# A change to a kernel

A Trainium2 kernel in raw Bass. Each change is traced through the code before it is run; then its result is given, and at the end why.

## The inputs

From the reference program:

~~~python
kernel_name = 'mk_cond_resid_d4_seqx_r4_e90b1c'
~~~

The reference program's inputs, by name, type and shape:

~~~text
x: float32 [128, 64, 1024]
itok_B_8_3872: int32 [128]
itok_B_0_15: int32 [128]
itok_B_6_15: int32 [128]
itok_B_0_2: int32 [128]
L0_cond_log_dt: float32 [64]
L0_cond_C: float32 [64, 64, 2]
L0_cond_log_A_real: float32 [64, 64]
L0_cond_A_imag: float32 [64, 64]
L0_cond_D: float32 [64]
L1_cond_weights: float32 [16, 64, 64]
L2_cond_base_weight: float32 [1024, 1024]
L2_cond_base_bias: float32 [1024]
L2_cond_lora_A_w: float32 [32, 16, 1024]
L2_cond_lora_B_w: float32 [32, 1024, 16]
L3_cond_W: float32 [1024, 1024]
L3_cond_lora_A: float32 [5, 1024, 32]
L3_cond_lora_B_w: float32 [1024, 32]
~~~

## The kernel

This version passes the check below. Parts that the changes do not touch are left out, as marked.

~~~python
import math
import concourse.bass as bass
from concourse import mybir
F32, F32R = mybir.dt.float32, mybir.dt.float32r
I32, I16, U16 = mybir.dt.int32, mybir.dt.int16, mybir.dt.uint16
ALU = mybir.AluOpType
ACT = mybir.ActivationFunctionType
B, C, T = 128, 64, 1024
N = 64
P = 128
K8 = T // P
S1 = 16
# ... lines 13 to 15 left out
G = 32
HB = T // 2
# ... lines 18 to 34 left out
M1, M2, M5, M4 = range(4)
M6, M7, M3 = range(3)
def program(nc, x, xt_in, steps, cond, adapter, labeler, log_dt, ssm_c, log_a_real, a_imag, ssm_d,
            mix_w, w2, bias2, lora2_a, lora2_b, w3, lora3_a, lora3_b, out):
    base = (nc.sbuf_base + 63) // 64 * 64
    def at(name, shape, dtype, offset):
        size = math.prod(shape[1:]) * mybir.dt.size(dtype)
        assert base + offset + size <= LAYOUT_END, (name, base + offset + size)
        return nc.alloc_sbuf_tensor_at(name, shape, dtype, offset=base + offset), (offset + size + 31) // 32 * 32
    def f(ap):
        return ap.bitcast(F32)
# ... lines 46 to 50 left out
    def plain(i, half, m):
        start = 8 * WIDE + (half * 3 + m) * HB
        return weights[:, i, start:start + HB]
    def quadrant(i, half, m):
        return wide(i, half, m)[:, 0:HB]
    raw_m5, raw_m4, raw_m6, raw_m7 = [], [], [], []
    for i in range(4):
        for raws, start in ((raw_m5, (4 + M5) * WIDE), (raw_m4, (4 + M4) * WIDE),
                            (raw_m6, 8 * WIDE + (3 + M6) * HB), (raw_m7, 8 * WIDE + (3 + M7) * HB)):
            raws.append(at(f"raw{start}_{i}", [P, HB], F32, o_w[i] + 4 * start)[0])
    ident, o = at("ident", [P, P], F32, o_fixed)
    index, o = at("index", [1, 3 * B], I32, o)
    mix, o_mask = at("mix", [P, S1, C], F32, o)
    b3t, _ = at("b3t", [P, T], F32, o)
# ... lines 65 to 77 left out
    b2raw3, o = at("b2raw3", [P, K8, P], F32, o)
# ... lines 79 to 97 left out
    par = nat("par", 4 * 2 * N)
# ... lines 99 to 101 left out
    p2, o = [None] * K8, o_w[1]
    for i in (1, 5):
        p2[i], o = at(f"p2_{i}", [P, K8, P], F32, o)
    o_c = o + AR // P * 4 * T
    for i in (0, 4, 3, 7):
        p2[i], o = at(f"p2_{i}", [P, K8, P], F32, o)
# ... lines 108 to 111 left out
    for i in (2, 6):
        p2[i], o = at(f"p2_{i}", [P, K8, P], F32, o)
    b2raw, o_b2 = at("b2raw", [P, K8, 3 * P], F32, o)
    b2_out, o = at("b2_out", [P, 2, T], F32R, o_b2)
    lora3_out, _ = at("lora3_out", [P, L3N, K8, R3], F32, o_b2)
# ... lines 117 to 124 left out
    kern, _ = at("kern", [G, C, G], F32, o_fac_t)
    assert o <= o_fixed
    p2_late, o = [], o_fac_w
    for i in (3, 7):
        t, o = at(f"p2_late{i}", [P, K8, P], F32, o)
        p2_late.append(t)
# ... lines 131 to 139 left out
    for i in range(2):
        for name, to, shape, dtype in (
                ("ut", ut, [P, 2, K8, P], F32R), ("dt", dt, [P, 2, 2, P], F32R),
                ("toep", toep, [P, 2, TOEP + TFOLD], F32R), ("tri", tri, [P, P], F32)):
            t, o = at(f"{name}{i}", shape, dtype, o)
            to.append(t)
        if i == 0:
            udiff, o = at("udiff", [P, 2, P], F32, o)
            P3_PART = 4
            xt[1], o = at("xt1", [P, K8, P], F32, o)
            lags_first, _ = at("lags_first", [P, T], F32, o)
            yo[0], o = at("yo0", [P, T], F32, o)
            assert o <= o_x + P3_PART * 8 * T
    lags[1], o_lags2 = at("lags1", [P, T], F32, o)
    lags[2], o = at("lags2", [P, T], F32, o_lags2)
    xt[2], o = at("xt2", [P, K8, P], F32, o)
# ... lines 156 to 162 stand in the diff
    o = o_x
    def place(name, shape, dtype=F32):
        nonlocal o
        t, o = at(name, shape, dtype, o)
        return t
    xa11, xs1, xa12, xa22 = (place(n, [P, 2, K4, P], F32R) for n in ("xa11", "xs1", "xa12", "xa22"))
    o_sums = o
    xs2, xs4, xs3 = (place(n, [P, 2, K4, P], F32R) for n in ("xs2", "xs4", "xs3"))
    s2, s4, s3 = (at(n, [P, K4, P], F32, o_sums + 4 * T * i + 2 * T)[0] for i, n in enumerate(("s2", "s4", "s3")))
    a11, a21, a22, a12, s1 = (place(n, [P, K4, P]) for n in ("a11", "a21", "a22", "a12", "s1"))
    def both(name, shape, dtype=F32):
        return [place(f"{name}{v}", shape, dtype) for v in range(2)]
    y_out = both("y_out", [P, T])
    stack = [place("stack0", [P, 2, T], F32R), None]
    tab3, x_nat, x1_in, tab2 = [None] * 2, [None] * 2, [None] * 2, [None] * 2
    stack[1], _ = at("stack1", [P, 2, T], F32R, o_last)
# ... lines 179 to 186 left out
    assert o == o_last
# ... lines 188 to 190 left out
    assert o <= o_rest
    x1_in[0], o = at("x1_in0", [P, T], F32, o_rest)
    m_gath = both("m_gath", [P, P])
    hrow = both("hrow", [P, P])
    x_nat[1], o = at("x_nat1", [P, T], F32, o_rest + 4 * T + 4 * TFOLD)
    tab2[0], o = at("tab2_0", [P, 2, K8, R2], F32, o)
    late_first, _ = at("late_first", [P, 4, HB], U16, o_x + 8 * T)
    psum = nc.alloc_psum_tensor("ps", [P, 4 * T], F32)
    ps = [psum[:, i * T:(i + 1) * T] for i in range(4)]
    kern_d = nc.dram_tensor("kern_d", [C, T + P], F32).ap()
    x1_d = nc.dram_tensor("x1_d", [B, C, T], F32).ap()
    b2_d = nc.dram_tensor("b2_d", [A2N, R2, 2, T], F32).ap()
    c_d = nc.dram_tensor("c_d", [AR + 1, LR], F32).ap()
    b3_d = nc.dram_tensor("b3_d", [R3, 2, T], F32).ap()
    row_d = nc.dram_tensor("row_d", [2, T], F32).ap()
# ... lines 206 to 219 stand in the diff
        return J[name] + 1
    def freed(name):
        return J[name] + 1 if J[name] < J["par"] else J[name]
    SMALL, LATER = 3, 7
    CONSTS = 7 + 12 + 2
    sem = nc.alloc_semaphore
    in_small, in_later, in_b2, in_b2_3, in_a3, in_b3, in_mix = (
        sem(f"in_{n}") for n in ("small", "later", "b2", "b2_3", "a3", "b3", "mix"))
    in_w3 = [sem(f"in_w3_{i}") for i in range(K8)]
    in_w2 = [sem(f"in_w2_{i}") for i in range(K8)]
    in_late = [sem(f"in_late{i}") for i in range(2)]
    consts = sem("consts")
    chain = sem("chain")
    pchain = sem("pchain")
    base_ready = sem("base_ready")
# ... lines 235 to 240 left out
    w3_ready, p2_first, p2_ready = sem("w3_ready"), sem("p2_first"), sem("p2_ready")
    job_done, p3_hi, p3_lo = sem("job_done"), sem("p3_hi"), sem("p3_lo")
    job_free = sem("job_free")
    d_hi, d_raw = sem("d_hi"), sem("d_raw")
    staged_hi, staged_lo = sem("staged_hi"), sem("staged_lo")
# ... lines 246 to 248 left out
    b2_hi, b2_stored = sem("b2_hi"), sem("b2_stored")
# ... lines 250 to 268 left out
    b2_rows = b2_d.rearrange("a r h t -> (a r) h t")
# ... lines 270 to 318 left out
    def products_of(v):
        return ((M1, 0), (M2, 1)) if v == 0 else ((M5, 0), (M4, 1))
    def ids(eng, n, v, base_of):
        limit = A2N if base_of == B else L3N
        return [eng.value_load(index[0:1, bass.ds(4 * n + 2 * v + base_of + b, 1)], min_val=0, max_val=limit - 1) for b in range(2)]
# ... lines 324 to 331 left out
    def load_stack(eng, v, a):
        for b in range(2):
            row = b * (R2 + R3)
            eng.dma_start(f(stack[v][row:row + R2]), b2_d[bass.ds(a[b], 1)].squeeze(0)).then_inc(stack_landed[v], 16)
            eng.dma_start(f(stack[v][KS + row:KS + row + R2, 0]),
                          b2_d[bass.ds(a[b], 1), :, 0, :].squeeze(0)).then_inc(stack_landed[v], 16)
    def h_high(act, n, v):
# ... lines 339 to 341 left out
        for m, part_of in products_of(v):
            for to, of in zip(h_table(0, m), tables(v, part_of)):
                ins = nc.scalar.activation(to, of, ACT.Copy)
# ... lines 345 to 357 left out
    with nc.Block() as block:
        @block.sync
        def _(sp):
            for to, of in ((logs[:, 0:N], log_a_real), (logs[:, N:N + 1], log_dt.unsqueeze(1)), (aim[:], a_imag)):
                sp.dma_start(to, of).then_inc(in_small, 16)
            def load_p2(to, i, landed):
                sp.dma_start(to[:], w2[i]).then_inc(landed, 16)
            for i in range(K8):
                sp.dma_start(w3_raw[:, i], w3[i]).then_inc(in_w3[i], 16)
                if i == 0:
                    load_p2(p2[0], 0, in_w2[0])
                if i == 2:
                    sp.wait_ge(consts, 7)
                    sp.dma_start(kern_d[:, T:T + P], zero[:]).then_inc(kern_stored, 16)
            for i in BLOCKS[1:]:
                load_p2(p2[i], i, in_w2[i])
            sp.dma_start(a3raw[:], lora3_a).then_inc(in_a3, 16)
            sp.dma_start(b2raw[:], lora2_b[:, :, 0:3 * P]).then_inc(in_b2, 16)
# ... lines 376 to 382 stand in the diff
            sp.dma_start(b3t[B3_ROWS], lora3_b).then_inc(in_b3, 16)
            sp.wait_ge(job_free, freed("c"))
            sp.dma_start(c_d[0:AR].rearrange("(m p) n -> p m n", p=P), c_out[:]).then_inc(c_stored, 16)
            sp.dma_start(c_d[AR:AR + 1], c_row[:]).then_inc(c_stored, 16)
            sp.wait_ge(factors, 1)
            for v in range(2):
                load_p2(p2_late[v], (3, 7)[v], in_late[v])
            sp.wait_ge(split_const, 4)
            sp.dma_start(row_d.unsqueeze(0), f(b2_out[0:1])).then_inc(const_stored, 16)
            sp.dma_start(b3_d, f(b2_out[B3_ROWS])).then_inc(const_stored, 16)
            for half in range(2):
                sp.dma_start(mix[C * half:C * half + C], mix_w.rearrange("s c d -> c s d")).then_inc(in_mix, 16)
            sp.wait_ge(kern_ready, 1)
            sp.dma_start(kern_d[:, 0:T].rearrange("h (q r) -> q h r", q=G), kern[:]).then_inc(kern_stored, 16)
# ... lines 397 to 401 left out
                ready(sp, tri_ready, h - BUFS + 1)
                ready(sp, toep_lo, h - BUFS + 1)
                sp.dma_start(lags_of(k, u)[:], toep_view[bass.ds(h, 1), :, :].squeeze(0)).then_inc(lags_in[u % BUFS], 16)
            def store_y(k, u):
                sp.wait_ge(y_front, UNROLL * k + u + 1)
                sp.wait_ge(y_back, UNROLL * k + u + 1)
                sp.dma_start(x1_d[:, bass.ds(UNROLL * k + u, 1), :].squeeze(1), yo[u % 2][:]).then_inc(x1_stored[u % 2], 16)
            sp.wait_ge(kern_stored, 32)
            sp.wait_ge(staged_lo, len(STAGED))
            load_lags(0, 0)
            load_x(0, 0)
            sp.wait_ge(p3_part, 1)
            load_lags(0, 1)
            load_x(0, 1)
# ... lines 416 to 423 stand in the diff
                    load_lags(k + (u + AHEAD) // UNROLL, (u + AHEAD) % UNROLL)
                    load_x(k + (u + AHEAD) // UNROLL, (u + AHEAD) % UNROLL)
                store_y(k, u)
            for u in range(UNROLL):
                channel(0, u)
            with sp.Fori(1, GROUPS - 1) as k:
                for u in range(UNROLL):
                    channel(k, u)
            for u in range(UNROLL - 3):
                channel(GROUPS - 1, u, loads=False)
            sp.wait_ge(c_stored, 32)
            sp.wait_ge(const_stored, 32)
            sp.wait_ge(a3_stored, 16)
            sp.wait_ge(toep_lo, C - 2)
# ... lines 438 to 453 left out
        def _(pool):
# ... lines 455 to 484 left out
            def stage_low(n):
                pool.wait_ge(staged_hi, n + 1)
                tt(staged[n % 2][:, 1], STAGED[n][1][:], f(staged[n % 2][:, 0]), ALU.subtract).then_inc(staged_lo, 1)
            def p2_identity(to, i, landed):
                pool.wait_ge(landed, 16)
                tt(to[:, i, :], to[:, i, :], ident[:], ALU.add).then_inc(p2_ready, 1)
            for i in BLOCKS[1:]:
                p2_identity(p2[i], i, in_w2[i])
                if i == 1:
                    pool.wait_ge(staged_lo, 1)
                    stage_low(1)
            def across(j):
                return part[:, j, :].unsqueeze(2).to_broadcast([P, C, G])
            def steps_of(j):
                return grid[:, j, :].unsqueeze(1).to_broadcast([P, C, G])
            stage_low(2)
            stage_low(3)
            pool.wait_ge(part_ready, 1)
            pool.wait_ge(bias_ready, 1)
            pool.wait_ge(p3_lo, K8)
            tt(fac_v[:], across(1), steps_of(0), ALU.mult).then_inc(fac_turns, 1)
            tt(fac_t[:], across(0), steps_of(0), ALU.mult).then_inc(fac_decay, 1)
            pool.wait_ge(fac_arg, 2)
            tt(fac_v[:], across(1), steps_of(1), ALU.mult).then_inc(fac_turns, 1)
# ... lines 509 to 515 stand in the diff
                        link(tt(mix[rows], mix[rows], ident[rows, C * half:C * half + C].unsqueeze(1).to_broadcast([C, S1, C]),
                                ALU.add))
                    for v in range(2):
                        p2_identity(p2_late[v], (3, 7)[v], in_late[v])
        @block.scalar
        def _(act):
            copy = nc.scalar.activation
            def trig(to, scale, bias):
                nc.scalar.activation(to, to, ACT.Sin, scale=scale, bias=bias).then_inc(fac_sin, 1)
            for to, of in ((cri[:], ssm_c.rearrange("h n c -> h (n c)")), (steps_all[:], steps.unsqueeze(0).to_broadcast([P, B])),
                           (dcol[:], ssm_d.unsqueeze(0).to_broadcast([G, C])),
                           (bias_col[:], bias2),
                           (index[:, 0:B], cond.unsqueeze(0)), (index[:, B:2 * B], adapter.unsqueeze(0)),
                           (index[:, 2 * B:3 * B], labeler.unsqueeze(0))):
                act.dma_start(to, of).then_inc(in_later, 16)
            def stage_high(n):
                name, of = STAGED[n]
                if name == "b2_3":
                    act.wait_ge(in_b2_3, 16)
                elif name[0] == "b":
                    act.wait_ge(in_b2, 16)
# ... lines 537 to 560 stand in the diff
            for i in range(K8):
                act.wait_ge(w3_ready, i + 1)
                copy(p3[:, i, 0, :], w3_raw[:, i], ACT.Copy).then_inc(p3_hi, 1)
                if i == 0:
                    stage_high(0)
            stage_high(1)
            act.wait_ge(trig_in, 1)
            nc.scalar.activation(sin1[:], frac[:], ACT.Sin, scale=TWO_PI).then_inc(trig_out, 1)
            nc.scalar.activation(sinh[:], frac[:], ACT.Sin, scale=TWO_PI / 2).then_inc(trig_out, 1)
            stage_high(2)
            stage_high(3)
            act.wait_ge(kern_stored, 16)
            act.wait_ge(part_ready, 1)
            lower_high(0)
            upper_high(0)
            act.wait_ge(fac_decay, 1)
            nc.scalar.activation(fac_t[:], fac_t[:], ACT.Exp).then_inc(fac_exp, 1)
            stage_high(4)
            act.wait_ge(fac_arg, 1)
            trig(fac_u[:], -TWO_PI, phase[:, 3:4])
            act.wait_ge(fac_arg, 2)
            trig(fac_w[:], -TWO_PI, phase[:, 4:5])
            act.wait_ge(a3_stored, 16)
            b2_high(0, b2_out)
            stage_high(5)
            act.wait_ge(b2_stored, 16)
            b2_high(1, b2_out)
            act.wait_ge(fac_decay, 2)
            nc.scalar.activation(fac_t[:], fac_t[:], ACT.Exp).then_inc(fac_exp, 1)
            act.wait_ge(fac_arg, 3)
            trig(fac_w[:], -TWO_PI, phase[:, 5:6])
# ... lines 592 to 615 stand in the diff
                ready(act, conv_done, h - 1)
                copy(ut[u % 2][:, 0, 0:SPLIT], xt[u % BUFS][:, 0:SPLIT], ACT.Copy).then_inc(ut_hi, 1)
                act.wait_ge(lags_in[u % BUFS], count_in(k, u) + 16)
                copy(toep[u % 2][:, 0, 0:TOEP], lags_of(k, u)[:, :T - TOEP - 1:-1], ACT.Copy)
                act.wait_ge(fold_ready, h + 1)
                copy(toep[u % 2][:, 0, TOEP:], fold[:, ::-1], ACT.Copy).then_inc(toep_hi, 1)
                act.wait_ge(diff_ready, h + 1)
                copy(dt[u % 2][:, 0], udiff[:], ACT.Copy).then_inc(dt_hi, 1)
                copy(tri[u % 2][:], lags_of(k, u)[:, :T - P - 1:-1], ACT.Copy).then_inc(tri_ready, 1)
            def front(k, u):
                h = UNROLL * k + u
                act.wait_ge(half_done, h + 1)
                ready(act, y_back, h)
                copy(shared_in[:], ps[1][:, (u % 2) * HB:(u % 2) * HB + QT], ACT.Copy).then_inc(shared_out, 1)
                ready(act, x1_stored[u % 2], count_in(k, u, 2))
                if isinstance(k, int) and k == u == 0:
                    act.wait_ge(toep_lo, 2)
                    act.wait_ge(tri_ready, 2)
                copy(yo[u % 2][:, 0:HB], ps[2 + u % 2][:, 0:HB], ACT.Copy).then_inc(y_front, 1)
            def channel(k, u, ahead=True):
                if ahead:
                    split_high(k + (u + 1) // UNROLL, (u + 1) % UNROLL)
# ... lines 638 to 647 stand in the diff
            for u in range(UNROLL):
                if u == UNROLL - 1:
                    for v in range(2):
                        h_high(act, 0, v)
                channel(GROUPS - 1, u, ahead=u < UNROLL - 1)
        @block.vector
        def _(dve):
            count = [0]
            def link(ins):
                count[0] += 1
                ins.then_inc(chain, 1)
                dve.wait_ge(chain, count[0])
            tt, ts, stt = nc.vector.tensor_tensor, nc.vector.tensor_scalar, nc.vector.scalar_tensor_tensor
            def w3_identity(i):
                dve.wait_ge(in_w3[i], 16)
# ... lines 663 to 667 left out
            def triangle():
# ... lines 669 to 671 left out
                tt(p2[0][:, 0, :], p2[0][:, 0, :], ident[:], ALU.add).then_inc(p2_first, 1)
# ... lines 673 to 675 left out
                tt(staged[0][:, 1], p2[0][:], f(staged[0][:, 0]), ALU.subtract).then_inc(staged_lo, 1)
# ... lines 677 to 728 left out
            p4 = par[:].rearrange("h (j d n) -> h j d n", j=4, d=2)
# ... lines 730 to 749 left out
                        link(ts(b3t[:], w3_raw[:, c, :], bias_col[:, c:c + 1], None, ALU.mult))
                    else:
                        ins = stt(b3t[:], w3_raw[:, c, :], bias_col[:, c:c + 1], b3t[:], ALU.mult, ALU.add)
                        if c < K8 - 1:
                            link(ins)
                        else:
                            ins.then_inc(bias_ready, 1)
            def reduced(to, of, j):
                link(ts(to, of, phase[:, j:j + 1], ROUND, ALU.add, ALU.add))
                stt(to, to, ROUND, of, ALU.subtract, ALU.subtract).then_inc(fac_arg, 1)
            def lower_low(i):
                t = target(f"d{i}")
                dve.wait_ge(job_done, done(f"d{i}"))
                nc.vector.tensor_copy(raw_m7[i][:], t[:, HB:T]).then_inc(d_raw, 1)
                dve.wait_ge(d_hi, 7 * i + 1)
# ... lines 765 to 782 stand in the diff
                                                      (plain(i, 1, M7), raw_m7[i][:], plain(i, 0, M7)),
                                                      (quadrant(i, 1, M4), raw_m4[i][:], quadrant(i, 0, M4)))):
                    if n not in which:
                        continue
                    dve.wait_ge(d_hi, 7 * i + 4 + n)
                    if n == 3:
                        dve.wait_ge(d_raw, 4 * i + 4)
                    tt(low, raw, f(high), ALU.subtract)
            def b2_low(m, to):
                dve.wait_ge(b2_hi, m + 1)
                tt(to[:, 1], target(f"b2_{m}"), f(to[:, 0]), ALU.subtract).then_inc(job_free, 1)
            dve.wait_ge(w3_ready, K8)
            bias_products(0, 2)
            dve.wait_ge(job_done, done("par"))
            t = target("par")
# ... lines 798 to 801 left out
            upper_low(0)
# ... lines 803 to 810 left out
            dve.wait_ge(staged_lo, 4)
            tt(staged[0][:, 1], STAGED[4][1], f(staged[0][:, 0]), ALU.subtract).then_inc(staged_lo, 1)
            dve.wait_ge(job_done, done("a3a"))
            for h in range(2):
                nc.vector.tensor_copy(lora3_out[:, :, 3 * h:3 * h + 3, :].rearrange("p l c r -> p c l r"),
                                      target("a3a")[:, h * HB:h * HB + 3 * LR].rearrange("p (c l r) -> p c l r", c=3, l=L3N)
                                      ).then_inc(chain if h == 0 else job_free, 1)
            count[0] += 1
            dve.wait_ge(job_done, done("a3b"))
            nc.vector.tensor_copy(lora3_out[:, :, 6:8, :].rearrange("p l c r -> p c l r"),
                                  target("a3b")[:, 0:2 * LR].rearrange("p (c l r) -> p c l r", c=2, l=L3N)).then_inc(job_free, 1)
            dve.wait_ge(fac_sin, 1)
            link(tt(fac_u[:], fac_u[:], across(2), ALU.mult))
            dve.wait_ge(fac_sin, 2)
            link(tt(fac_w[:], fac_w[:], across(3), ALU.mult))
            b2_low(0, b2_out)
            link(tt(fac_u[:], fac_u[:], fac_w[:], ALU.add))
            dve.wait_ge(fac_exp, 1)
            tt(fac_u[:], fac_u[:], fac_t[:], ALU.mult).then_inc(fac_sum, 1)
            dve.wait_ge(fac_sum, 1)
            tt(fac_t[:], across(0), steps_of(1), ALU.mult).then_inc(fac_decay, 1)
            dve.wait_ge(fac_turns, 2)
            reduced(fac_w[:], fac_v[:], 2)
            b2_low(1, b2_out)
            dve.wait_ge(fac_exp, 2)
# ... lines 836 to 841 stand in the diff
            link(nc.vector.tensor_copy(c_out[:, 3], t[:, HB:HB + LR]))
            nc.vector.tensor_copy(c_row[:], t[0:1, HB + LR:HB + 2 * LR]).then_inc(job_free, 1)
            dve.wait_ge(job_done, done("row"))
            nc.vector.tensor_copy(b3t[0:1], target("row")[0:1, :]).then_inc(job_free, 1)
            dve.wait_ge(in_b3, 16)
# ... lines 847 to 860 stand in the diff
            for i in range(2):
                dve.wait_ge(job_done, done(f"k{i}"))
                nc.vector.tensor_copy(kern[:, i * C // 2:(i + 1) * C // 2, :],
                                      target(f"k{i}")[0:G, :].rearrange("q (h r) -> q h r", r=G)).then_inc(job_free, 1)
            dve.wait_ge(job_free, freed("k1"))
# ... lines 866 to 880 stand in the diff
                tt(fold[:], lags_of(k, u)[:, 0:TFOLD], lags_of(k, u)[:, QT:QT + TFOLD], ALU.add).then_inc(fold_ready, 1)
                dve.wait_ge(x_in[u % BUFS], count_in(k, u) + 16)
                ready(dve, dt_lo, UNROLL * k + u)
                raw = xt[u % BUFS]
                tt(udiff[:], raw[:, 0:2], raw[:, 2:4], ALU.subtract).then_inc(diff_ready, 1)
            def split_low(k, u):
                h = UNROLL * k + u
                dve.wait_ge(ut_hi, h + 1)
                tt(ut[u % 2][:, 1, 0:SPLIT], xt[u % BUFS][:, 0:SPLIT], f(ut[u % 2][:, 0, 0:SPLIT]), ALU.subtract).then_inc(ut_lo, 1)
                dve.wait_ge(toep_hi, h + 1)
                tt(toep[u % 2][:, 1, 0:TOEP], lags_of(k, u)[:, :T - TOEP - 1:-1], f(toep[u % 2][:, 0, 0:TOEP]), ALU.subtract)
                dve.wait_ge(fold_ready, h + 1)
                tt(toep[u % 2][:, 1, TOEP:], fold[:, ::-1], f(toep[u % 2][:, 0, TOEP:]), ALU.subtract).then_inc(toep_lo, 1)
                dve.wait_ge(dt_hi, h + 1)
                tt(dt[u % 2][:, 1], udiff[:], f(dt[u % 2][:, 0]), ALU.subtract).then_inc(dt_lo, 1)
            def back(k, u):
                h = UNROLL * k + u
                y, to = ps[2 + u % 2], yo[u % 2]
                dve.wait_ge(conv_done, h + 1)
                dve.wait_ge(y_front, h + 1)
                tt(to[:, HB:HB + QT], y[:, HB:HB + QT], shared_in[:], ALU.add)
                tt(to[:, HB + QT:T], y[:, HB + QT:T], shared_in[:], ALU.subtract).then_inc(y_back, 1)
            def channel(k, u, ahead=2):
                if ahead > 0:
                    split_low(k + (u + 1) // UNROLL, (u + 1) % UNROLL)
                if ahead > 1:
                    sums(k + (u + 2) // UNROLL, (u + 2) % UNROLL)
                back(k, u)
            dve.wait_ge(p3_part, 1)
# ... lines 910 to 920 stand in the diff
            for u in range(UNROLL - 1):
                channel(GROUPS - 1, u, ahead=UNROLL - 1 - u)
            difference(dve, 0)
            dve.wait_ge(conv_done, C - 1)
            for v in range(2):
                for q in range(4):
                    nc.vector.tensor_scalar(late_first[:, 2 * v + q // 2, q % 2 * QT:q % 2 * QT + QT], ramp[:], float(q * QT),
                                            lens_cols[:, v:v + 1], ALU.add, ALU.is_ge).then_inc(masked, 1)
            h_low(dve, 0, 0)
            back(GROUPS - 1, UNROLL - 1)
            h_low(dve, 0, 1)
        @block.tensor
        def _(pe):
            mm = nc.tensor.matmul
            PASSES = ((0, 0), (0, 1), (1, 0))
            def job(name):
                j, to = J[name], ORDER[J[name]][1]
                users = [n for n, t in ORDER[:j] if t == to]
                if users and users[-1] == "par":
                    pe.wait_ge(part_ready, 1)
                elif users:
                    pe.wait_ge(job_free, freed(users[-1]))
                return ps[to]
# ... lines 944 to 947 left out
            stages = [n for n, _ in STAGED]
            def split_job(name):
                n = stages.index(name)
                t = job(name)
                pe.wait_ge(staged_lo, n + 1)
# ... lines 953 to 958 left out
                ins.then_inc(job_done, 1)
# ... lines 960 to 966 left out
            for c in range(K8):
                pe.wait_ge(p3_lo, c + 1)
                pe.wait_ge(staged_lo, 1)
                ins = chunk_of(target("d0"), 0, c)
            ins.then_inc(job_done, 1)
            def parameters():
                t = job("par")
                pe.wait_ge(base_ready, 1)
                pe.wait_ge(in_later, 16 * LATER)
                for q in range(4):
                    ins = nc.tensor.transpose(t[:, HB + q * C:HB + (q + 1) * C], par[:, q * 2 * N:(q + 1) * 2 * N], ident[0:C, 0:C])
                ins.then_inc(job_done, 1)
            split_job("d4")
            pe.wait_ge(p2_first, 1)
            pe.wait_ge(p2_ready, K8 - 1)
            pe.wait_ge(in_a3, 16)
            for name, first, end in (("a3a", 0, 6), ("a3b", 6, 8)):
                t = job(name)
                for i in range(first, end):
                    n = i - first
                    start = n // 3 * HB + n % 3 * LR
                    ins = over_chunks(t[:, start:start + LR], lambda c: p2[i][:, c, :], lambda c: a3raw[:, c, :])
# ... lines 989 to 995 stand in the diff
            for m in range(4):
                start = m // 3 * HB + m % 3 * LR
                over_chunks(t[:, start:start + LR], lambda c: b2raw3[:, c, :] if m == 3 else b2raw[:, c, m * P:(m + 1) * P],
                            lambda c: a3raw[:, c, :])
            over_chunks(t[0:1, HB + LR:HB + 2 * LR], lambda c: bias_col[:, c:c + 1], lambda c: a3raw[:, c, :]).then_inc(job_done, 1)
            t = job("row")
            pe.wait_ge(bias_ready, 1)
            for half in range(2):
                cols = slice(half * HB, (half + 1) * HB)
                ins = mm(t[0:1, cols], ones[:], b3t[:, cols], start=True, stop=True)
            ins.then_inc(job_done, 1)
            for name in ("d1", "d5"):
                split_job(name)
            pe.wait_ge(factors, 1)
            for q in range(2):
                t = job(f"k{q}")
                for h in range(C // 2):
# ... lines 1013 to 1019 stand in the diff
                pe.wait_ge(toep_lo, h + 1)
                pe.wait_ge(dt_lo, h + 1)
                ready(pe, y_front, h - 1)
                y, xs, ds, tp = ps[2 + u % 2], ut[u % 2], dt[u % 2], toep[u % 2]
                shared = ps[1][:, (u % 2) * HB:(u % 2) * HB + QT]
                for i in range(2):
                    for a, b in PASSES:
                        at_col = HB - i * P
                        mm(shared, ds[:, a, i, :], tp[:, b, at_col:at_col + QT],
                           start=i == a == b == 0, stop=i == a == 1)
                pe.wait_ge(ut_lo, h + 1)
                pe.wait_ge(tri_ready, h + 1)
                for half in range(2):
                    if half == 1:
                        ready(pe, y_back, h - 1)
                    for i in range(half_t - 1):
                        for a, b in PASSES:
                            mm(y[:, half * HB + i * P:(half + 1) * HB], xs[:, a, half * half_t + i, :], tp[:, b, 0:HB - i * P],
                               start=i == a == b == 0, stop=False)
                    ins = mm(y[:, (half + 1) * HB - P:(half + 1) * HB], xt[u % BUFS][:, (half + 1) * half_t - 1, :], tri[u % 2][:],
                             start=False, stop=half == 0)
                    if half == 0:
                        ins.then_inc(half_done, 1)
                for i in range(half_t):
                    to = HB if i >= 2 else HB + QT
                    at_col = TOEP + HB - i * P - P
                    for a, b in PASSES:
# ... lines 1047 to 1061 stand in the diff
                for u in range(UNROLL):
                    convolve(k, u)
    with nc.Block() as block:
        @block.sync
        def _(sp):
            def load_x1(n, v):
                sp.dma_start(x1_in[v][:], x1_rows[bass.ds(2 * n + v, 1)].squeeze(0)).then_inc(x1_landed[v], 16)
            def load_x(n, v):
                sp.dma_start(x_nat[v][:], x_rows[bass.ds(2 * n + v, 1)].squeeze(0)).then_inc(x_landed[v], 16)
            def load_c(v, a, l):
                for b in range(2):
                    rows = slice(b * (R2 + R3), b * (R2 + R3) + R2)
                    cols = bass.ds(l[b] * R3, R3)
                    sp.dma_start(c_gath[v][rows, H3], c_adapters[bass.ds(a[b], 1), :, cols].squeeze(0)).then_inc(c_landed[v], 16)
                    sp.dma_start(c_gath[v][KS + b:KS + b + 1, H3], c_d[AR:AR + 1, cols]).then_inc(c_landed[v], 16)
# ... lines 1077 to 1113 left out
        def _(pool):
# ... lines 1115 to 1117 left out
            def gather(n, v):
                for b in range(2):
                    s = pool.value_load(index[0:1, bass.ds(4 * n + 2 * v + b, 1)], min_val=0, max_val=S1 - 1)
# ... lines 1121 to 1139 left out
        def _(act):
            copy = nc.scalar.activation
            def take(n, q, raw, operand=None, bank=MIX_BANK):
                mixing = acc[:, bank, :].rearrange("p (i m) -> p i m", i=K4)
                act.wait_ge(mixed, 4 * n + q + 1)
                ins = copy(raw[:], mixing, ACT.Copy)
                if operand is not None:
                    ins = copy(operand[:, 0], mixing, ACT.Copy)
                ins.then_inc(quarter_read, 1)
            def s1_high(n):
                act.wait_ge(s1_raw, n + 1)
                copy(xs1[:, 0], s1[:], ACT.Copy).then_inc(s1_hi, 1)
# ... lines 1152 to 1158 left out
            def pair(n, last_one):
                act.wait_ge(s_raw, 3 * n + 1)
                copy(xs2[:, 0], s2[:], ACT.Copy).then_inc(s_hi, 1)
                act.wait_ge(s_raw, 3 * n + 2)
                copy(xs4[:, 0], s4[:], ACT.Copy).then_inc(s_hi, 1)
                act.wait_ge(m1_done, n + 1)
                ready(act, y_stored[0], 16 * n)
                copy(halves(y_out[0][:, 0:HB]), of_s, ACT.Copy).then_inc(m1_copied, 1)
                act.wait_ge(s_raw, 3 * n + 3)
                copy(xs3[:, 0], s3[:], ACT.Copy).then_inc(s_hi, 1)
                act.wait_ge(m5_done, n + 1)
                ready(act, y_stored[1], 16 * n)
                copy(halves(y_out[1][:, HB:T]), of_v, ACT.Copy).then_inc(m5_copied, 1)
# ... lines 1172 to 1175 left out
                copy(halves(y_out[0][:, 0:HB]), of_s, ACT.Copy).then_inc(y11_copied, 1)
# ... lines 1177 to 1205 left out
        def _(dve):
# ... lines 1207 to 1324 left out
        def _(pe):
# ... lines 1326 to 1354 left out
            def plain_product(operand, m, bank, chunks, opens):
                for i in chunks:
                    for a, b in PASSES:
                        ins = mm(acc[:, bank], operand[:, a, i, :], plain(i, b, m), start=opens and i == a == b == 0,
# ... lines 1359 to 1374 left out
            def pair(n, last_one):
# ... lines 1376 to 1382 left out
                wide_product(xs1, M5, V_LEFT, V_RIGHT, ALL, True).then_inc(m5_done, 1)
                pe.wait_ge(a12_lo, n + 1)
                pe.wait_ge(m1_copied, n + 1)
                wide_product(xa12, M2, S_LEFT, S_RIGHT, ALL, False).then_inc(m2_done, 1)
                pe.wait_ge(a22_lo, n + 1)
                pe.wait_ge(m5_copied, n + 1)
                wide_product(xa22, M4, V_LEFT, V_RIGHT, FRONT, False)
                turn(n, 0)
                wide_product(xa22, M4, V_LEFT, V_RIGHT, BACK, False).then_inc(m4_done, 1)
# ... lines 1392 to 1396 left out
                plain_product(xs2, M6, P_BANK, FRONT, True)
                turn(n, 1)
                plain_product(xs2, M6, P_BANK, BACK, False).then_inc(m6_done, 1)
# ... lines 1400 to 1409 left out
                plain_product(xs4, M3, Q_BANK, ALL, True)
# ... lines 1411 to 1414 left out
                plain_product(xs3, M7, P_BANK, ALL, False).then_inc(m7_done, 1)
# ... lines 1416 to 1460 left out
~~~

## The check

Each version is built for the chip and then run in the instruction-level simulator with its race detector on. The run must end, and the outputs must be finite and agree with the reference within bounds. A version can fail by a data race, a semaphore race, a deadlock, NaN or inf, wrong values, a read of memory that it has not written, or a refusal by the build. The simulator fills memory that was never written with NaN and refuses most reads of bytes that still belong to an earlier tile. The race detector takes semaphore waits and drains, with what follows from them, as order. Queue order serves between TensorE's matmuls and transposes, except in the row-tile case below; on another engine it does not order a compute instruction's write after an earlier compute instruction's read, whatever the distance. It also counts as data races, when nothing orders them, two engines on one PSUM bank and 32-partition quadrant, reads included; two matmuls from different row tiles of one tiling mode into one bank and quadrant; and two Pool instructions in which different Q7 cores both read or both write the same 16 partitions, the cores being counted from each operand's start partition. A wait on an engine's compute instruction covers its earlier compute instructions. Most reads of SBUF or PSUM bytes last written under another tensor's name are refused, padding included.

## Change 1, to the kernel above

~~~diff
--- before.py
+++ after.py
@@ -156,7 +156,6 @@
     shared_in, o = at("shared_in", [P, QT], F32, o)
     yo[1], o = at("yo1", [P, T], F32, o)
     o_last = o
-    b2_last, _ = at("b2_last", [P, 2, T], F32R, o_last)
     lags[3], o = at("lags3", [P, T], F32, o)
     xt[3], o = at("xt3", [P, K8, P], F32, o)
     assert o <= o_rest
@@ -206,14 +205,14 @@
     a2_d = lora2_a
     a3_d = nc.dram_tensor("a3_d", [L3N, P, K8 * R3], F32).ap()
     ORDER = [
-        ("d0", 0), ("d4", 3), ("par", 1), ("a3a", 2), ("a3b", 1), ("b2_0", 0), ("b2_1", 3), ("b2_2", 2),
-        ("c", 1), ("row", 0), ("d1", 3), ("d5", 2), ("k0", 1), ("k1", 0),
-        ("d2", 3), ("d6", 2), ("d3", 1), ("d7", 2), ("b2_3", 0)]
+        ("d0", 0), ("d4", 3), ("par", 1), ("a3a", 2), ("a3b", 1), ("b2_0", 0), ("b2_1", 3), ("b2_2", 2), ("b2_3", 0),
+        ("c", 1), ("row", 3), ("d1", 2), ("d5", 0), ("k0", 1), ("k1", 3),
+        ("d2", 2), ("d6", 3), ("d3", 1), ("d7", 0)]
     J = {name: j for j, (name, _) in enumerate(ORDER)}
     JOBS = len(ORDER)
     BLOCKS = (0, 4, 1, 5, 2, 6, 3, 7)
     STAGED = [("d0", p2[0]), ("d4", p2[4])] + [(f"b2_{m}", b2raw[:, :, m * P:(m + 1) * P]) for m in range(3)] + [
-        ("d1", p2[1]), ("d5", p2[5]), ("d2", p2[2]), ("d6", p2[6]), ("d3", p2_late[0]), ("d7", p2_late[1]), ("b2_3", b2raw3)]
+        ("b2_3", b2raw3), ("d1", p2[1]), ("d5", p2[5]), ("d2", p2[2]), ("d6", p2[6]), ("d3", p2_late[0]), ("d7", p2_late[1])]
     def target(name):
         return ps[ORDER[J[name]][1]]
     def done(name):
@@ -376,7 +375,7 @@
             sp.dma_start(b2raw3[:], lora2_b[:, :, 3 * P:AR]).then_inc(in_b2_3, 16)
             sp.wait_ge(job_free, freed("a3b"))
             sp.dma_start(a3_d.rearrange("l p n -> p l n"), lora3_out[:].rearrange("p l c r -> p l (c r)")).then_inc(a3_stored, 16)
-            for m in range(3):
+            for m in range(4):
                 sp.wait_ge(job_free, freed(f"b2_{m}"))
                 sp.dma_start(b2_rows[m * P:(m + 1) * P], f(b2_out[:])).then_inc(b2_stored, 16)
             sp.wait_ge(job_done, done("row"))
@@ -416,8 +415,6 @@
             sp.wait_ge(job_done, JOBS)
             load_lags(0, 2)
             load_x(0, 2)
-            sp.wait_ge(job_free, freed("b2_3"))
-            sp.dma_start(b2_rows[3 * P:4 * P], f(b2_last[:])).then_inc(b2_stored, 16)
             sp.wait_ge(b2_stored, 16 * (AR // P))
             def channel(k, u, loads=True):
                 if loads or u < UNROLL - AHEAD:
@@ -509,7 +506,7 @@
             pool.wait_ge(staged_lo, 5)
             for n in range(5, len(STAGED)):
                 stage_low(n)
-                if n == 6:
+                if n == 8:
                     pool.wait_ge(in_mix, 32)
                     for half in range(2):
                         rows = slice(C * half, C * half + C)
@@ -537,24 +534,30 @@
                 elif n == 0:
                     act.wait_ge(p2_first, 1)
                 else:
-                    act.wait_ge(p2_ready, (0, 1, 0, 0, 0, 2, 3, 4, 5, 8, 9)[n])
+                    act.wait_ge(p2_ready, (0, 1, 0, 0, 0, 0, 2, 3, 4, 5, 8, 9)[n])
                 if n >= 2:
                     act.wait_ge(job_done, done(STAGED[n - 2][0]))
                 copy(staged[n % 2][:, 0], of[:], ACT.Copy).then_inc(staged_hi, 1)
             def lower_high(i):
                 act.wait_ge(job_done, done(f"d{i}"))
                 copy(quadrant(i, 0, M1), target(f"d{i}")[:, 0:HB], ACT.Copy).then_inc(d_hi, 1)
-            def upper_high(i):
+            def upper_high(i, which=range(6)):
                 t = target(f"d{i + 4}")
-                act.wait_ge(job_done, done(f"d{i + 4}"))
-                copy(quadrant(i, 0, M2), t[:, 0:HB], ACT.Copy).then_inc(d_hi, 1)
-                act.wait_ge(d_raw, 4 * i + 3)
-                copy(plain(i, 0, M3), t[:, HB:T], ACT.Copy).then_inc(d_hi, 1)
-                copy(quadrant(i, 0, M5), raw_m5[i][:], ACT.Copy).then_inc(d_hi, 1)
-                copy(plain(i, 0, M6), raw_m6[i][:], ACT.Copy).then_inc(d_hi, 1)
-                copy(plain(i, 0, M7), raw_m7[i][:], ACT.Copy).then_inc(d_hi, 1)
-                act.wait_ge(d_raw, 4 * i + 4)
-                copy(quadrant(i, 0, M4), raw_m4[i][:], ACT.Copy).then_inc(d_hi, 1)
+                if 0 in which:
+                    act.wait_ge(job_done, done(f"d{i + 4}"))
+                    copy(quadrant(i, 0, M2), t[:, 0:HB], ACT.Copy).then_inc(d_hi, 1)
+                if 1 in which:
+                    act.wait_ge(d_raw, 4 * i + 3)
+                    copy(plain(i, 0, M3), t[:, HB:T], ACT.Copy).then_inc(d_hi, 1)
+                if 2 in which:
+                    copy(quadrant(i, 0, M5), raw_m5[i][:], ACT.Copy).then_inc(d_hi, 1)
+                if 3 in which:
+                    copy(plain(i, 0, M6), raw_m6[i][:], ACT.Copy).then_inc(d_hi, 1)
+                if 4 in which:
+                    copy(plain(i, 0, M7), raw_m7[i][:], ACT.Copy).then_inc(d_hi, 1)
+                if 5 in which:
+                    act.wait_ge(d_raw, 4 * i + 4)
+                    copy(quadrant(i, 0, M4), raw_m4[i][:], ACT.Copy).then_inc(d_hi, 1)
             def b2_high(m, to):
                 act.wait_ge(job_done, done(f"b2_{m}"))
                 copy(to[:, 0], target(f"b2_{m}"), ACT.Copy).then_inc(b2_hi, 1)
@@ -592,24 +595,25 @@
             act.wait_ge(b2_stored, 32)
             b2_high(2, b2_out)
             stage_high(6)
-            act.wait_ge(staged_lo, 7)
+            act.wait_ge(b2_stored, 48)
+            b2_high(3, b2_out)
+            stage_high(7)
+            act.wait_ge(staged_lo, 8)
             act.wait_ge(c_stored, 32)
             lower_high(1)
-            stage_high(7)
+            stage_high(8)
             upper_high(1)
-            stage_high(8)
-            act.wait_ge(staged_lo, 9)
-            act.wait_ge(b2_stored, 48)
+            stage_high(9)
+            act.wait_ge(staged_lo, 10)
+            act.wait_ge(b2_stored, 64)
             act.wait_ge(const_stored, 32)
             lower_high(2)
-            stage_high(9)
+            stage_high(10)
             upper_high(2)
-            stage_high(10)
-            act.wait_ge(staged_lo, 11)
+            stage_high(11)
+            act.wait_ge(staged_lo, 12)
             act.wait_ge(kern_stored, 32)
             lower_high(3)
-            stage_high(11)
-            upper_high(3)
             def split_high(k, u):
                 h = UNROLL * k + u
                 act.wait_ge(x_in[u % BUFS], count_in(k, u) + 16)
@@ -638,10 +642,10 @@
                 front(k, u)
             act.wait_ge(p3_part, 1)
             split_high(0, 0)
-            b2_high(3, b2_last)
             act.wait_ge(job_done, JOBS)
             for u in range(UNROLL):
                 channel(0, u)
+                upper_high(3, (u - 1,))
             with act.Fori(1, GROUPS - 1) as k:
                 for u in range(UNROLL):
                     channel(k, u)
@@ -765,18 +769,23 @@
                 tt(quadrant(i, 1, M1), t[:, 0:HB], f(quadrant(i, 0, M1)), ALU.subtract)
                 dve.wait_ge(d_raw, 4 * i + 1)
                 tt(raw_m5[i][:], raw_m7[i][:], t[:, 0:HB], ALU.subtract).then_inc(job_free, 1)
-            def upper_low(i):
+            def upper_low(i, which=range(5)):
                 t = target(f"d{i + 4}")
-                dve.wait_ge(job_done, done(f"d{i + 4}"))
-                dve.wait_ge(job_free, freed(f"d{i}"))
-                tt(raw_m6[i][:], t[:, HB:T], raw_m5[i][:], ALU.subtract).then_inc(d_raw, 1)
-                tt(raw_m7[i][:], t[:, HB:T], raw_m7[i][:], ALU.subtract).then_inc(d_raw, 1)
-                dve.wait_ge(d_raw, 4 * i + 3)
-                dve.wait_ge(d_hi, 7 * i + 2)
-                tt(raw_m4[i][:], t[:, 0:HB], raw_m6[i][:], ALU.subtract).then_inc(d_raw, 1)
-                tt(quadrant(i, 1, M2), t[:, 0:HB], f(quadrant(i, 0, M2)), ALU.subtract)
-                dve.wait_ge(d_hi, 7 * i + 3)
-                tt(plain(i, 1, M3), t[:, HB:T], f(plain(i, 0, M3)), ALU.subtract).then_inc(job_free, 1)
+                if 0 in which:
+                    dve.wait_ge(job_done, done(f"d{i + 4}"))
+                    dve.wait_ge(job_free, freed(f"d{i}"))
+                    tt(raw_m6[i][:], t[:, HB:T], raw_m5[i][:], ALU.subtract).then_inc(d_raw, 1)
+                if 1 in which:
+                    tt(raw_m7[i][:], t[:, HB:T], raw_m7[i][:], ALU.subtract).then_inc(d_raw, 1)
+                if 2 in which:
+                    dve.wait_ge(d_raw, 4 * i + 3)
+                    dve.wait_ge(d_hi, 7 * i + 2)
+                    tt(raw_m4[i][:], t[:, 0:HB], raw_m6[i][:], ALU.subtract).then_inc(d_raw, 1)
+                if 3 in which:
+                    tt(quadrant(i, 1, M2), t[:, 0:HB], f(quadrant(i, 0, M2)), ALU.subtract)
+                if 4 in which:
+                    dve.wait_ge(d_hi, 7 * i + 3)
+                    tt(plain(i, 1, M3), t[:, HB:T], f(plain(i, 0, M3)), ALU.subtract).then_inc(job_free, 1)
             def sums_low(i, which=range(4)):
                 for n, (low, raw, high) in enumerate(((quadrant(i, 1, M5), raw_m5[i][:], quadrant(i, 0, M5)),
                                                       (plain(i, 1, M6), raw_m6[i][:], plain(i, 0, M6)),
@@ -836,6 +845,7 @@
             dve.wait_ge(fac_sin, 3)
             tt(fac_v[:], fac_w[:], fac_t[:], ALU.mult).then_inc(factors, 1)
             b2_low(2, b2_out)
+            b2_low(3, b2_out)
             t = target("c")
             dve.wait_ge(job_done, done("c"))
             link(nc.vector.tensor_copy(c_out[:, 0:3], t[:, 0:3 * LR].rearrange("p (m n) -> p m n", m=3)))
@@ -847,14 +857,14 @@
             ts(b3t[B3_ROWS], b3t[B3_ROWS], 0.5, None, ALU.mult).then_inc(b3_scaled, 1)
             dve.wait_ge(b3_scaled, 1)
             dve.wait_ge(job_free, freed("row"))
-            dve.wait_ge(b2_stored, 48)
+            dve.wait_ge(b2_stored, 64)
             for rows in (slice(0, 1), B3_ROWS):
                 nc.vector.tensor_copy(b2_out[rows, 0], b3t[rows]).then_inc(split_const, 1)
             dve.wait_ge(split_const, 2)
             for rows in (slice(0, 1), B3_ROWS):
                 tt(b2_out[rows, 1], b3t[rows], f(b2_out[rows, 0]), ALU.subtract).then_inc(split_const, 1)
             sums_low(0)
-            dve.wait_ge(staged_lo, 7)
+            dve.wait_ge(staged_lo, 8)
             dve.wait_ge(c_stored, 32)
             lower_low(1)
             upper_low(1)
@@ -866,15 +876,14 @@
             link(ts(dcol[:], dcol[:], 1.0, last[:], ALU.add, ALU.mult))
             tt(kern[:, :, G - 1], kern[:, :, G - 1], dcol[:], ALU.add).then_inc(kern_ready, 1)
             sums_low(1)
-            dve.wait_ge(staged_lo, 9)
+            dve.wait_ge(staged_lo, 10)
             dve.wait_ge(const_stored, 32)
             lower_low(2)
             upper_low(2)
             sums_low(2)
-            dve.wait_ge(staged_lo, 11)
+            dve.wait_ge(staged_lo, 12)
             dve.wait_ge(kern_stored, 32)
             lower_low(3)
-            upper_low(3)
             def sums(k, u):
                 dve.wait_ge(lags_in[u % BUFS], count_in(k, u) + 16)
                 ready(dve, toep_lo, UNROLL * k + u)
@@ -910,11 +919,10 @@
             sums(0, 0)
             split_low(0, 0)
             sums(0, 1)
-            b2_low(3, b2_last)
             for u in range(UNROLL):
                 channel(0, u)
-                if 1 <= u <= 4:
-                    sums_low(3, (u - 1,))
+                upper_low(3, ((0,), (1,), (2, 3), (4,), (), (), (), ())[u])
+                sums_low(3, (u - 4,))
             with dve.Fori(1, GROUPS - 1) as k:
                 for u in range(UNROLL):
                     channel(k, u)
@@ -989,7 +997,7 @@
                     if i == 3:
                         parameters()
                 ins.then_inc(job_done, 1)
-            for m in range(3):
+            for m in range(4):
                 split_job(f"b2_{m}")
             t = job("c")
             pe.wait_ge(in_b2_3, 16)
@@ -1013,7 +1021,7 @@
                     c = q * C // 2 + h
                     ins = mm(t[0:G, h * G:(h + 1) * G], fac_u[:, c, :], fac_v[:, c, :], start=True, stop=True)
                 ins.then_inc(job_done, 1)
-            for name in ("d2", "d6", "d3", "d7"):
+            for name in ("d2", "d6", "d3"):
                 split_job(name)
             def convolve(k, u):
                 h = UNROLL * k + u
@@ -1047,15 +1055,15 @@
                         ins = mm(y[:, to:to + QT], xs[:, a, i, :], tp[:, b, at_col:at_col + QT],
                                  start=False, stop=i == half_t - 1 and a == 1)
                 ins.then_inc(conv_done, 1)
-            t = job("b2_3")
-            n = stages.index("b2_3")
+            t = job("d7")
+            n = stages.index("d7")
             pe.wait_ge(staged_lo, n + 1)
             for c in range(K8):
                 ins = chunk_of(t, n, c)
                 if c == P3_PART - 1:
                     ins.then_inc(p3_part, 1)
             ins.then_inc(job_done, 1)
-            pe.wait_ge(job_free, freed("d7"))
+            pe.wait_ge(job_free, freed("d3"))
             for u in range(UNROLL):
                 convolve(0, u)
             with pe.Fori(1, GROUPS) as k:
~~~

### Trace

1. Hunks in order.
- `b2_last` is removed.
- ORDER moves `b2_3` to J=8. New indices and targets: c 9 (ps1), row 10 (ps3), d1 11 (ps2), d5 12 (ps0), k0 13 (ps1), k1 14 (ps3), d2 15 (ps2), d6 16 (ps3), d3 17 (ps1), d7 18 (ps0).
- STAGED: b2_3 is n=5, d1 6, d5 7, d2 8, d6 9, d3 10, d7 11.
- SP stores four b2 blocks from `b2_out`; the late store goes.
- Pool's mix and `p2_late` identities move to n==8.
- The `p2_ready` table gains one entry.
- `upper_high` and `upper_low` are split by `which`.
- ACT and DVE gain `b2_high(3)`/`b2_low(3)`; `staged_lo` counts rise by one, `b2_stored` to 64.
- `upper_high(3)`, `upper_low(3)`, `sums_low(3)` are spread over channels u=0..7.
- PE runs `b2_3` early, `d7` last, then waits `freed("d3")`.

2. Counting `job_free`. `freed` gives J+1 below J["par"]=2 and J above it: a3a 3, a3b 4, b2_0..b2_3 5..8, c 9, row 10, d1 11, d5 12, k0 13, k1 14, d2 15, d6 16, d3 17, d7 18. All printed increments are on DVE. Printed order after a3b: `b2_low` 0, 1, 2, 3, c_row, row, `lower_low(1)`, `upper_low(1)`, k0, k1, `lower_low(2)`, `upper_low(2)`, `lower_low(3)`, then `upper_low(3,(4,))` at u=3. That gives 5 to 18, matching ORDER.

3. PSUM reuse. b2_3 waits freed(b2_0)=5, c 4, row freed(b2_1)=6, d1 7, d5 8, k0 9, k1 10, d2 11, d6 14, d3 13, d7 freed(d5)=12. Each freeing DVE instruction follows a wait on ACT's read: `b2_hi`, `d_hi 7i+1` or `d_hi 7i+3`. `convolve` writes ps1, ps2, ps3 after `job_free` 17, which covers d2 (15), d6 (16), d3 (17). The printed `convolve` never touches ps0, so d7 may be read there during the channels.

4. Do ACT and DVE meet on a bank of ps0? The Trainium skill, "PSUM — Partial Sum Buffer", counts two engines on one bank and quadrant as a collision even for reads. Bank 0:HB: ACT `which=0` (d_hi 23 = 7·3+2), and DVE 2 and 3 follow `d_hi, 7 * i + 2`. Bank HB:T: DVE 0 and 1 (d_raw 14, 15), ACT 1 waits `d_raw` 15, DVE 4 waits `d_hi` 24. Both banks alternate under waits.

5. `b2_out` reuse. ACT `b2_high(3)` follows `b2_stored, 48`; DVE `b2_low(3)` follows `b2_hi` 4; SP stores after 8; DVE rewrites after 64. Stores are serial, since each needs a free that needs the earlier store. Could they deadlock? `b2_low(3)` needs job b2_3, which needs `staged_lo` 6 from Pool `stage_low(5)`, behind `fac_arg, 2` and `staged_lo, 5`. DVE passes both earlier, and ACT's `stage_high(5)` precedes. `done("c")` is waited after `b2_low(3)`, as PE orders them.

6. `p2_ready` table. Pool order over BLOCKS[1:]: 4→1, 1→2, 5→3, 2→4, 6→5, 3→6, 7→7, late 8, 9. Entries n=6..11 are 2, 3, 4, 5, 8, 9, which fit. n=5 takes the `in_b2_3` branch. `stage_high(10)` needs 8, produced after `stage_low(8)` and `in_mix`. SP issues mix after `split_const` 4, which follows `b2_stored` 64 and `in_b3`, itself behind done("row")=11. None of these needs n≥8. `stage_high(7)` needs done(b2_3), `stage_high(8)` done(d1), and PE's d1 needs only `staged_lo` 7 and free 7.

7. Overwriting `p2` through `weights`. `p2` starts at `o_w[1]`: blocks 1, 5 lie in weights[1]. Writers of weights[1] wait `staged_lo` 8 (d5 is n=7), of weights[2] 10 (d6 is n=9), of weights[3] 12 (d7 is n=11). Each is the last block's n+1. Pool reads `b2raw3` at n=5, covered by all three. ACT waits `b2_stored` 64 before `lower_high(2)`; DVE passes 64 earlier.

8. Tail before the loop. ACT: `stage_high(11)` needs done(d6)=17; `staged_lo` 12; `lower_high(3)` needs done(d3)=18, giving d_hi 22. PE d7 needs `staged_lo` 12 and free 12, then `p3_part` and done 19. DVE `lower_low(3)` gives d_raw 13, waits d_hi 22, frees 17. PE can then convolve. ACT's `split_high(0,0)` and DVE's `split_low(0,0)` follow `p3_part`.

9. Interleaving; the tuple has 8 entries, so UNROLL=8 is implied.
- ACT after channel u: u=0 none (`-1`), u=1 part 0, u=2 part 1 (d_raw 15), u=3..5 parts 2..4, u=6 part 5 (d_raw 16), u=7 `(6,)` none.
- DVE after channel u: u=0 part 0 (done 19, free 17), u=1 part 1, u=2 parts 2, 3 (d_hi 23), u=3 part 4 (d_hi 24), u=4..7 `sums_low` n=0..3 (d_hi 25..28).
- ACT u=2 needs DVE u=1, and DVE `channel(0,1)` needs ACT's `split_high(0,2)` and `front(0,1)`, both in ACT's channel 1. DVE u=2 needs ACT u=1, u=3 needs ACT u=2, u=4 needs ACT u=3, u=7 needs ACT u=6, which needs DVE u=2. ACT's `channel(u)` needs DVE's `sums(u+1)` from channel u-1 and `back(u-1)`. Every cross wait points to an earlier u, so no cycle forms.

10. Same-engine neighbours on DVE. Part 0 reads `raw_m5` after `job_free` 17. Part 1 rewrites `raw_m7[3]`, which `lower_low(3)` read; the same wait covers it, as it does the d_raw 13 copy. Part 2 reads `raw_m6` after d_raw 15. ACT parts 2..4 read raws behind the d_raw 15 wait at u=2. `sums_low` n=0 writes `quadrant(3,1,M5)`, the bytes of `raw_m5[3]`, after d_hi 25 covers ACT's read; DVE's own earlier read is covered by d_raw 15. n=3 waits d_hi 28 and d_raw 16.

11. Aliases with the convolution buffers. `p3` feeds job d7 where it fed b2_3: `p3_part` still fires at chunk 3 and SP's loads of slot 2 still wait `job_done, JOBS`. `lags[3]` formerly overlapped `b2_last` and is now unshared; SP keeps `b2_stored` 64. The removed `b2_high(3, b2_last)` took a wait on done 19, and `act.wait_ge(job_done, JOBS)` stays. DVE now runs `channel(0,0)` without done 19: `back(0,0)` follows `conv_done`, which PE issues after d7, but `split_low(0,1)` and `sums(0,2)` come first. `sums(0,2)` waits `lags_in`, loaded after JOBS; `split_low(0,1)` waits `ut_hi` 2 from ACT after JOBS. Both are ordered.

12. Second block. PE reads weights[3] there; its parts made from d3 and d7 are written last by DVE at u=7 and ACT at u=6, long before `conv_done` for later channels, which waits on `toep_lo`. PE now waits for 17 rather than the old freed(d7); ps0's next writer lies in omitted lines. The placement of `staged`, `o_rest` and `c_out` against the channel buffers is also left out.

13. `b3t` and `row`. SP loads `b3t` after done("row"); PE's row on ps3 follows free 6; k1 follows free 10. The `c` job reads `b2raw3` beside Pool's read only, two reads of SBUF on different engines.

14. Weighing. Counts, bank alternation and the interleaved waits all close on printed lines. The riskiest new access is ACT's read of ps0[:, HB:T] between DVE's reads during the channels, closed by `act.wait_ge(d_raw, 4 * i + 3)` and `dve.wait_ge(d_hi, 7 * i + 3)`. A residual risk is an alias race in the omitted layout. The version is expected to pass.

Verdict before the run: it passes the check (chance of passing: 77 in 100).

### Result

The version passed the check. It also gave the right result on a Trainium2 chip.

## Why change 1 passed

A near version failed with a data race:

~~~text
PsumBankConflict: PSUM bank conflict (core 0): DVE READ(ps) and the earlier Activation READ(ps) both use PSUM bank 6, partitions 0-31, and nothing orders them: the earlier instruction is Activation instruction #23 and engine DVE is only synchronized with Activation instructions through #22.
Prior Instruction I-834 : ACT Activation wait:S[job_done]>=2 out=[dt.float32r@weights_49_set+608:[[31744, 128], [1, 512]]] in=[dt.float32@ps_set+3072:[[4096, 128], [1, 512]], 0, 1, 0] func=ActivationFunctionType.Copy  update:S[d_hi]++1
[cut]
~~~

From that version to this one:

~~~diff
--- before.py
+++ after.py
@@ -780,7 +780,7 @@
                 if 2 in which:
                     dve.wait_ge(d_raw, 4 * i + 3)
+                    dve.wait_ge(d_hi, 7 * i + 2)
                     tt(raw_m4[i][:], t[:, 0:HB], raw_m6[i][:], ALU.subtract).then_inc(d_raw, 1)
                 if 3 in which:
-                    dve.wait_ge(d_hi, 7 * i + 2)
                     tt(quadrant(i, 1, M2), t[:, 0:HB], f(quadrant(i, 0, M2)), ALU.subtract)
                 if 4 in which:
~~~

The change holds because ScalarE and VectorE still take turns on each PSUM bank, now also where `upper_high(3)` and `upper_low(3)` are spread over the channels. The rule comes from the Trainium skill, "PSUM — Partial Sum Buffer": two engines on one bank and 32-partition quadrant collide, reads against reads included.

The tightest place is `t[:, 0:HB]`. ACT reads it in `copy(quadrant(i, 0, M2), t[:, 0:HB], ACT.Copy)` and increments `d_hi` to `7 * i + 2`. DVE reads it in parts 2 and 3 of `upper_low`. The line `dve.wait_ge(d_hi, 7 * i + 2)` stands ahead of the `raw_m4` subtraction and so covers both.

The near version moved that wait down to part 3, where the SBUF data dependence lies. Its message names ACT instruction I-834, waiting on `job_done>=2`, which is `done("d4")`, so i=0. That instruction reads `ps` at element 3072, the start of `ps[3]`; 3072/512 is bank 6. The DVE instruction is cut from the message, but the moved wait uncovers exactly one DVE instruction, the `raw_m4` subtraction, which reads `t[:, 0:HB]`. Its only remaining wait, `d_raw, 4 * i + 3`, counts DVE's own work, and `lower_low` had waited only for `d_hi` 1. That wait covers the copy of `lower_high(0)`, which stands directly before this one in ACT's queue, and so matches "through #22" while the copy is #23. The original kernel had the wait in the safe position, and this change keeps it there. The near version on a chip: not run.

The trace in hindsight. Step 4 decided it: "DVE 2 and 3 follow `d_hi, 7 * i + 2`" is the line the near version displaced. The step ran it for i=3 on `ps[0]`; the near failure came at i=0 on `ps[3]`, through the same function.

Several side remarks are wrong, and none changes the verdict. Step 3 says that each freeing DVE instruction follows a wait on ACT's read; the printed lines that free a3b, c, row, k0 and k1 have no such wait, and ACT has no printed read of those results. Step 9 says that every cross wait points to an earlier u; DVE's `channel(0, u)` waits on ACT's channel of the same u, and no cycle forms because ACT's waits on DVE point to an earlier u, apart from `toep_lo` 2 in `front(0,0)`, which DVE's `split_low(0,1)` gives ahead of `back(0,0)` and needs only ACT's `split_high(0,1)`, issued before `front(0,0)`. Step 11 calls `lags[3]` unshared, but `stack[1]` is still placed at `o_last`. Step 12 contrasts 17 with the old `freed("d7")`, which was also 17; only the job behind the count changed. Step 13 names Pool as the only other reader of `b2raw3`; ACT's `stage_high(5)` reads it too, and both reads end before the `c` job, behind PE's wait for `staged_lo` 6.

Step 2 counted printed `job_free` increments only, with the call of `lower_low(0)`, which frees d0, in left-out lines. Step 9 inferred UNROLL=8 from the tuple. Steps 7 and 11 rested on an unprinted layout, and step 12 declared its left-out lines. The pass settles these doubts for the checker: no alias race with the channel buffers, and no unordered later writer of `ps[0]`.

To carry over. When a PSUM evacuation shared by ScalarE and VectorE is split into parts, check that the cross-engine wait precedes the first read of each bank, not only the instruction that consumes the other engine's SBUF output.
